# A change to a kernel

A Trainium2 kernel in Tile. Each change is traced through the code before it is run; then its result is given, and at the end why.

## The inputs

The reference program's inputs, by name, type and shape:

~~~text
L0_attn_x: float32 [4, 1024, 256]
L0_attn_norm_scale: float32 [256]
L0_attn_w_in: float32 [256, 1024]
L0_attn_conv_w: float32 [4, 1, 512]
L0_attn_conv_b: float32 [512]
L0_attn_A_log: float32 [512, 16]
L0_attn_D: float32 [512]
L0_attn_w_xproj: float32 [512, 48]
L0_attn_w_dt: float32 [16, 512]
L0_attn_b_dt: float32 [512]
L0_attn_w_out: float32 [512, 256]
L0_ffn_norm_weight: float32 [256]
L0_ffn_router_w: float32 [8, 256]
L0_ffn_sw1: float32 [256, 1024]
L0_ffn_sb1: float32 [1024]
L0_ffn_sw2: float32 [1024, 256]
L0_ffn_sb2: float32 [256]
L0_ffn_ew1: float32 [8, 256, 1024]
L0_ffn_eb1: float32 [8, 1024]
L0_ffn_ew2: float32 [8, 1024, 256]
L0_ffn_eb2: float32 [8, 256]
~~~

## The kernel

This version passes the check below.

~~~python
from contextlib import ExitStack
import concourse.bass as bass
import concourse.tile as tile
from concourse import mybir
from concourse.masks import make_identity
from concourse._compat import with_exitstack
F32 = mybir.dt.float32
AF = mybir.ActivationFunctionType
ALU = mybir.AluOpType
AX = mybir.AxisListType
P = 128
NSEQ, SEQ, D = 4, 1024, 256
DI = 2 * D
N = 16
R = 16
K = 4
H = 1024
E = 8
TOPK = 2
CHUNKS = [(512, 512)] * NSEQ
LEN, FIRST = {}, {}
for _b, _lens in enumerate(CHUNKS):
    for _c, _len in enumerate(_lens):
        LEN[_b, _c], FIRST[_b, _c] = _len, sum(_lens[:_c])
MAXC = max(LEN.values())
KD = D // P
KB = DI // P
HB = H // P
QUAD = 32
NPROJ = 4 * QUAD
CW, CB, CD, CDT, CA = 0, K, K + 1, K + 2, K + 3
NCHAN = K + 3 + N
SHARED = E
BS = P
TOKENS = NSEQ * SEQ
CAP = TOKENS
BLOCKS, _so_far = {}, 0
for (_b, _c), _len in LEN.items():
    _rows = (_b * SEQ + FIRST[_b, _c] + _len) * TOPK // BS
    _goal = _rows + E // 2 if _rows == TOKENS * TOPK // BS else max(_rows - (E - 3 if not _so_far else E // 2), 0)
    BLOCKS[_b, _c], _so_far = _goal - _so_far, _goal
_sure = 0
for (_b, _c), _len in list(LEN.items())[:-1]:
    _rows = (_b * SEQ + FIRST[_b, _c] + _len) * TOPK // BS
    _sure = min(_sure + BLOCKS[_b, _c], max(_rows - (E - 1), 0))
AT_END = TOKENS * TOPK // BS + E - 1 - _sure
NB = max(AT_END, *BLOCKS.values())
WEIGHT, TOKEN, W = D, D + 1, D + 2
STRIDE = CAP + BS
NS = BS + E * STRIDE
I32, U32 = mybir.dt.int32, mybir.dt.uint32
BF16 = mybir.dt.bfloat16
@with_exitstack
def mamba_moe_kernel(
    ctx: ExitStack,
    tc: tile.TileContext,
    x: bass.AP,
    norms: bass.AP,
    w_in: bass.AP,
    chan: bass.AP,
    w_xproj: bass.AP,
    w_dt: bass.AP,
    w_out: bass.AP,
    router: bass.AP,
    b1: bass.AP,
    b2: bass.AP,
    sw1: bass.AP,
    sw2: bass.AP,
    ew1: bass.AP,
    ew2: bass.AP,
    out: bass.AP,
):
    nc = tc.nc
    const = ctx.enter_context(tc.tile_pool(name="const", bufs=1))
    small = ctx.enter_context(tc.tile_pool(name="small", bufs=2))
    one = ctx.enter_context(tc.tile_pool(name="one", bufs=1))
    two = ctx.enter_context(tc.tile_pool(name="two", bufs=2))
    wide = ctx.enter_context(tc.tile_pool(name="wide", bufs=3))
    hid = ctx.enter_context(tc.tile_pool(name="hid", bufs=4))
    dram = ctx.enter_context(tc.tile_pool(name="dram", bufs=2, space=bass.MemoryType.DRAM))
    ps_mix = ctx.enter_context(tc.tile_pool(name="ps_mix", bufs=3, space=bass.MemoryType.PSUM))
    ps_da = ctx.enter_context(tc.tile_pool(name="ps_da", bufs=2, space=bass.MemoryType.PSUM))
    ps_up = ctx.enter_context(tc.tile_pool(name="ps_up", bufs=2, space=bass.MemoryType.PSUM))
    ps_dn = ctx.enter_context(tc.tile_pool(name="ps_dn", bufs=1, space=bass.MemoryType.PSUM))
    def load_x(b, c):
        first, n = FIRST[b, c], LEN[b, c]
        t = two.tile([P, n // P, D], F32, tag="x", name=f"x_{b}_{c}", bufs=3)
        nc.sync.dma_start(t, x[b, first : first + n, :].rearrange("(t p) d -> p t d", p=P))
        return t
    first_x = load_x(0, 0)
    norms_sb = const.tile([P, 2, KD], F32, tag="norms", name="norms_sb")
    nc.sync.dma_start(norms_sb, norms)
    w_in_sb = const.tile([P, KD, 2 * DI], F32, tag="w_in", name="w_in_sb")
    for half in (slice(0, DI), slice(DI, 2 * DI)):
        nc.sync.dma_start(w_in_sb[:, :, half], w_in[:, half].rearrange("(k p) m -> p k m", p=P))
    chan_sb = const.tile([P, KB, NCHAN], F32, tag="chan", name="chan_sb")
    nc.sync.dma_start(chan_sb, chan.rearrange("(k p) m -> p k m", p=P))
    w_xp_sb = const.tile([P, KB, NPROJ], F32, tag="w_xp", name="w_xp_sb")
    nc.gpsimd.memset(w_xp_sb[:, :, R:QUAD], 0.0)
    for start, of in ((0, slice(0, R)),) + tuple((q * QUAD, slice(R, R + 2 * N)) for q in (1, 2, 3)):
        part = w_xproj[:, of].rearrange("(k p) m -> p k m", p=P)
        nc.sync.dma_start(w_xp_sb[:, :, start : start + part.shape[2]], part)
    w_dt_sb = const.tile([R, DI], F32, tag="w_dt", name="w_dt_sb")
    nc.sync.dma_start(w_dt_sb, w_dt)
    w_out_sb = const.tile([P, KB, D], F32, tag="w_out", name="w_out_sb")
    nc.sync.dma_start(w_out_sb, w_out.rearrange("(k p) m -> p k m", p=P))
    router_sb = const.tile([P, KD, E], F32, tag="router", name="router_sb")
    nc.sync.dma_start(router_sb, router.rearrange("(k p) e -> p k e", p=P))
    b2_sb = const.tile([E + 1, D], F32, tag="b2", name="b2_sb")
    nc.sync.dma_start(b2_sb, b2)
    ident = const.tile([P, P], F32, tag="ident", name="ident")
    make_identity(nc, ident)
    pick = const.tile([P, QUAD], BF16, tag="pick", name="pick")
    picked = one.tile([P, QUAD], F32, tag="o", name="picked")
    nc.vector.tensor_tensor(
        picked, ident[:, QUAD : 2 * QUAD], ident[:, 2 * QUAD : 3 * QUAD], ALU.add
    )
    nc.vector.tensor_tensor(pick, picked, ident[:, 3 * QUAD :], ALU.add)
    before = const.tile([P, E, E], F32, tag="before", name="before")
    nc.gpsimd.memset(before, 1.0)
    nc.gpsimd.affine_select(
        out=before,
        in_=before,
        pattern=[[1, E], [-1, E]],
        compare_op=ALU.is_gt,
        fill=0.0,
        base=0,
        channel_multiplier=0,
    )
    upper = const.tile([P, P], F32, tag="upper", name="upper")
    ones = const.tile([P, P], F32, tag="ones", name="ones")
    nc.gpsimd.memset(ones, 1.0)
    nc.gpsimd.memset(upper, 1.0)
    nc.gpsimd.affine_select(
        out=upper, in_=upper, pattern=[[1, P]], compare_op=ALU.is_gt, fill=0.0, base=0,
        channel_multiplier=-1,
    )
    count = max(NB, CAP // BS + 1)
    steps_i = one.tile([P, count], I32, tag="o", name="steps_i")
    nc.gpsimd.iota(steps_i, pattern=[[1, count]], base=0, channel_multiplier=0)
    steps = const.tile([P, count], F32, tag="steps", name="steps")
    nc.vector.tensor_copy(steps, steps_i)
    starts = const.tile([P, E], F32, tag="starts", name="starts")
    nc.vector.tensor_scalar(starts, steps[:, 0:E], float(STRIDE), float(BS), ALU.mult, ALU.add)
    full_at = const.tile([P, CAP // BS + 1], F32, tag="full_at", name="full_at")
    nc.vector.tensor_scalar(full_at, steps[:, 0 : CAP // BS + 1], float(BS), None, ALU.mult)
    a_sb = chan_sb[:, :, CA : CA + N]
    nc.scalar.activation(a_sb, a_sb, AF.Exp)
    nc.vector.tensor_scalar(a_sb, a_sb, -1.0, None, ALU.mult)
    state = const.tile([P, KB, N], F32, tag="state", name="state")
    eps = const.tile([P, 1], F32, tag="eps", name="eps")
    nc.vector.memset(eps, 1e-5)
    halos = const.tile([P, 2, KB, K - 1], F32, tag="halo", name="halos")
    rows_of = dram.tile([NS, W], F32, tag="rows", name="rows", bufs=1)
    sums_of = dram.tile([P + TOKENS, D], F32, tag="sums", name="sums", bufs=1)
    empty = const.tile([P, W], F32, tag="empty", name="empty")
    nc.gpsimd.memset(empty, 0.0)
    nc.gpsimd.iota(
        empty[:, TOKEN : TOKEN + 1].bitcast(I32), pattern=[[1, 1]], base=0, channel_multiplier=1
    )
    def fill():
        nc.sync.dma_start(rows_of[0:BS, :], empty)
        nc.sync.dma_start(sums_of[0:P, :], empty[:, 0:D])
    def rsqrt(v, name, engine=nc.gpsimd):
        shape = list(v.shape)
        half = small.tile(shape, I32, tag="half", name=f"half_{name}")
        nc.vector.tensor_scalar(half, v.bitcast(I32), 1, None, ALU.logical_shift_right)
        y = small.tile(shape, F32, tag="root", name=f"root_{name}")
        nc.vector.tensor_scalar(y.bitcast(I32), half, -1.0, float(0x5F3759DF), ALU.mult, ALU.add)
        t = small.tile(shape, F32, tag="nt", name=f"nt_{name}")
        for _ in range(3):
            engine.tensor_tensor(t, y, y, ALU.mult)
            engine.tensor_tensor(t, t, v, ALU.mult)
            engine.tensor_scalar(t, t, -0.5, 1.5, ALU.mult, ALU.add)
            engine.tensor_tensor(y, y, t, ALU.mult)
        return y
    def stats(src, mv, tiles, name):
        for t in range(tiles.start, tiles.stop):
            st = small.tile([P, 6], F32, tag="bnst", name=f"bnst_{name}_{t}")
            nc.vector.bn_stats(st, src[:, t, :])
            nc.vector.bn_aggr(mv[:, t, :], st)
    def to_channels(hn, which, dst, name):
        for k in range(KD):
            pt = ps_mix.tile([P, hn.shape[1] * P], F32, tag="mix", name=f"pt_{name}_{k}")
            for t in range(hn.shape[1]):
                nc.tensor.transpose(
                    pt[:, t * P : (t + 1) * P], hn[:, t, k * P : (k + 1) * P], ident
                )
            yield
            nc.scalar.activation(
                dst[:, k, :], pt, AF.Identity, scale=norms_sb[:, which, k : k + 1]
            )
    def scaled(src, scale, mean, dst, name):
        tiles = src.shape[1]
        shift = small.tile([P, tiles], F32, tag="shift", name=f"shift_{name}")
        nc.gpsimd.tensor_tensor(shift, mean, scale, ALU.mult)
        nc.gpsimd.tensor_scalar(shift, shift, -1.0, 0.0, ALU.mult, ALU.add)
        for t in range(tiles):
            nc.scalar.activation(
                dst[:, t, 0:D], src[:, t, :], AF.Identity,
                bias=shift[:, t : t + 1], scale=scale[:, t : t + 1],
            )
    xs_in, gates, scans, channels, routes = {(0, 0): first_x}, {}, {}, {}, {}
    chunks = list(LEN)
    def planned(b, c):
        return AT_END if (b, c) == chunks[-1] else BLOCKS[b, c]
    shared_left = []
    sofar_of, done_of, taken_from, blocks_over = [], [], [], []
    def front(b, c):
        s = f"{b}_{c}"
        TC, TT = LEN[b, c], LEN[b, c] // P
        x_sb = xs_in[b, c]
        alone = (b, c) == chunks[0]
        hn = two.tile([P, TT, D], F32, tag="rowset", name=f"hn1_{s}")
        ms = small.tile([P, TT], F32, tag="ms", name=f"ms_{s}")
        for t in range(TT):
            nc.scalar.activation(
                hn[:, t, :], x_sb[:, t, :], AF.Square, accum_out=ms[:, t : t + 1]
            )
        nc.scalar.activation(ms, ms, AF.Identity, bias=eps, scale=1.0 / D)
        rstd = rsqrt(ms, f"r1_{s}", nc.vector if alone else nc.gpsimd)
        for _ in range(3):
            yield
        for t in range(TT):
            nc.scalar.activation(
                hn[:, t, :], x_sb[:, t, :], AF.Identity, scale=rstd[:, t : t + 1]
            )
        yield
        hT = two.tile([P, KD, TC], F32, tag="hT", name=f"hT_{s}")
        yield from to_channels(hn, 0, hT, f"n1_{s}")
        yield
        def projected(m):
            pi = ps_mix.tile([P, TC], F32, tag="mix", name=f"pi_{s}_{m}")
            for k in range(KD):
                nc.tensor.matmul(
                    pi, lhsT=w_in_sb[:, k, m * P : (m + 1) * P], rhs=hT[:, k, :],
                    start=(k == 0), stop=(k == KD - 1),
                )
            return pi
        def gate():
            res = one.tile([P, KB, TC], F32, tag="res", name=f"res_{s}")
            for m in range(KB):
                pi = projected(KB + m)
                yield
                nc.scalar.copy(res[:, m, :], pi)
                yield
            gates[b, c] = res
            if (b, c) == chunks[-1]:
                nc.scalar.activation(res, res, AF.Silu)
        xs = two.tile([P, KB, TC], F32, tag="xs", name=f"xs_{s}")
        for k in range(KB):
            pi, xk = projected(k), xs[:, k, :]
            yield
            nc.scalar.activation(
                xk, pi, AF.Identity,
                bias=chan_sb[:, k, CB : CB + 1], scale=chan_sb[:, k, CW + K - 1 : CW + K],
            )
            if c + 1 < len(CHUNKS[b]):
                nc.scalar.copy(halos[:, c % 2, k, :], pi[:, TC - (K - 1) :])
            for back in range(1, K):
                tap = chan_sb[:, k, CW + K - 1 - back : CW + K - back]
                nc.vector.scalar_tensor_tensor(
                    xk[:, back:], pi[:, 0 : TC - back], tap, xk[:, back:], ALU.mult, ALU.add
                )
            if alone:
                nc.scalar.activation(xk, xk, AF.Silu)
            yield
        if c > 0:
            halo = halos[:, (c - 1) % 2]
            come = one.tile([P, KB, K - 1], F32, tag="come", name=f"come_{s}")
            part = one.tile([P, KB, K - 1], F32, tag="come1", name=f"come1_{s}")
            for back in range(K - 1, 0, -1):
                to = come if back == K - 1 else part
                nc.gpsimd.tensor_tensor(
                    to[:, :, 0:back], halo[:, :, K - 1 - back :],
                    chan_sb[:, :, CW + K - 1 - back : CW + K - back].to_broadcast([P, KB, back]),
                    ALU.mult,
                )
                if back < K - 1:
                    nc.gpsimd.tensor_tensor(
                        come[:, :, 0:back], come[:, :, 0:back], part[:, :, 0:back], ALU.add
                    )
            nc.gpsimd.tensor_tensor(xs[:, :, 0 : K - 1], xs[:, :, 0 : K - 1], come, ALU.add)
            yield
            yield
        place = chunks.index((b, c))
        if place:
            gate_before = gates[chunks[place - 1]]
            nc.scalar.activation(gate_before, gate_before, AF.Silu)
        if not alone:
            nc.scalar.activation(xs, xs, AF.Silu)
        pp = ps_mix.tile([NPROJ, TC], F32, tag="mix", name=f"pp_{s}")
        for k in range(KB):
            nc.tensor.matmul(
                pp, lhsT=w_xp_sb[:, k, :], rhs=xs[:, k, :], start=(k == 0), stop=(k == KB - 1)
            )
        parts = two.tile([NPROJ, TC], BF16, tag="parts", name=f"parts_{s}")
        yield
        proj = one.tile([R, TC], F32, tag="proj", name=f"proj_{s}")
        nc.scalar.copy(proj, pp[0:R, :])
        nc.scalar.copy(parts, pp)
        left = ps_mix.tile([NPROJ, TC], F32, tag="mix", name=f"left_{s}")
        low = slice(2 * QUAD, NPROJ)
        nc.vector.tensor_tensor(left[low, :], pp[low, :], parts[low, :], ALU.subtract)
        yield
        nc.scalar.copy(parts[low, :], left[low, :])
        low = slice(3 * QUAD, NPROJ)
        nc.vector.tensor_tensor(parts[low, :], left[low, :], parts[low, :], ALU.subtract)
        delta = two.tile([P, KB, TC], F32, tag="delta", name=f"delta_{s}")
        y = two.tile([P, KB, TC], F32, tag="y", name=f"y_{s}")
        for k in range(KB):
            pz = ps_mix.tile([P, TC], F32, tag="mix", name=f"pz_{s}_{k}")
            nc.tensor.matmul(
                pz, lhsT=w_dt_sb[:, k * P : (k + 1) * P], rhs=proj, start=True, stop=True
            )
            yield
            bdt = chan_sb[:, k, CDT : CDT + 1]
            dk = delta[:, k, :]
            e = two.tile([P, TC], F32, tag="e", name=f"e_{s}_{k}")
            nc.scalar.activation(e, pz, AF.Abs, bias=bdt)
            if alone:
                nc.vector.tensor_scalar(dk, pz, bdt, 0.0, ALU.add, ALU.max)
                tc.keep_in_program_order(nc.scalar.activation(e, e, AF.Exp, scale=-1.0))
                yk = y[:, k, :]
                nc.vector.tensor_scalar(yk, e, 1.0, None, ALU.add)
                nc.vector.scalar_tensor_tensor(e, yk, 1.0, e, ALU.subtract, ALU.subtract)
                nc.vector.tensor_tensor(dk, dk, e, ALU.subtract)
                continue
            nc.scalar.activation(dk, pz, AF.Relu, bias=bdt)
            nc.scalar.activation(e, e, AF.Exp, scale=-1.0)
            u = ps_mix.tile([P, TC], F32, tag="mix", name=f"u_{s}_{k}")
            nc.scalar.activation(u, e, AF.Identity, bias=1.0)
            nc.scalar.activation(y[:, k, :], e, AF.Identity, bias=1.0)
            yield
            nc.vector.scalar_tensor_tensor(e, u, 1.0, e, ALU.subtract, ALU.subtract)
            nc.gpsimd.tensor_tensor(dk, dk, e, ALU.subtract)
        nc.scalar.activation(y, y, AF.Ln)
        for blocks in [slice(k, k + 1) for k in range(KB)] if alone else [slice(0, KB)]:
            db, xb = delta[:, blocks, :], xs[:, blocks, :]
            engine = nc.vector if alone else nc.gpsimd
            engine.tensor_tensor(db, db, y[:, blocks, :], ALU.add)
            yield
            for k in range(blocks.start, blocks.stop):
                nc.scalar.activation(
                    y[:, k, :], xs[:, k, :], AF.Identity, scale=chan_sb[:, k, CD : CD + 1]
                )
            engine.tensor_tensor(xb, xb, db, ALU.mult)
        scans[b, c] = (xs, delta, y, parts, gate)
        yield
    def over_partitions(step, row):
        b, c, n = step
        TC = LEN[b, c]
        pb = ps_mix.tile([P, TC], F32, tag="mix", name=f"pb_{b}_{c}_{row}")
        nc.tensor.matmul(
            pb, lhsT=pick[:, row : row + 1].to_broadcast([P, P]), rhs=scans[b, c][3],
            start=True, stop=True,
        )
        return pb
    on_pool = KB - 1
    def inputs(step, pb):
        b, c, n = step
        xs, TC = scans[b, c][0], LEN[b, c]
        copy = two.tile([P, TC], F32, tag="b", name=f"b_{b}_{c}_{n}")
        nc.scalar.copy(copy, pb)
        hs = wide.tile([P, KB, TC], F32, tag="s", name=f"hs_{b}_{c}_{n}")
        nc.vector.tensor_tensor(
            hs[:, 0:on_pool, :], xs[:, 0:on_pool, :],
            pb.unsqueeze(1).to_broadcast([P, on_pool, TC]), ALU.mult,
        )
        nc.gpsimd.tensor_tensor(hs[:, on_pool, :], xs[:, on_pool, :], copy, ALU.mult)
        return hs
    def scan(step, hs, of):
        b, c, n = step
        delta, TC = scans[b, c][1], LEN[b, c]
        for k in of:
            da = ps_da.tile([P, TC], F32, tag="da", name=f"da_{b}_{c}_{n}_{k}")
            nc.scalar.activation(
                da, delta[:, k, :], AF.Exp, scale=chan_sb[:, k, CA + n : CA + n + 1]
            )
            nc.vector.tensor_tensor_scan(
                hs[:, k, :], da, hs[:, k, :], 0.0 if c == 0 else state[:, k, n : n + 1],
                ALU.mult, ALU.add,
            )
    def keep(step, hs):
        b, c, n = step
        if c + 1 < len(CHUNKS[b]):
            nc.scalar.copy(state[:, :, n : n + 1], hs[:, :, LEN[b, c] - 1 : LEN[b, c]])
    def outputs(step, hs, pb):
        b, c, n = step
        y = scans[b, c][2]
        nc.vector.tensor_tensor(hs, hs, pb.unsqueeze(1).to_broadcast([P, KB, LEN[b, c]]), ALU.mult)
        nc.gpsimd.tensor_tensor(y, y, hs, ALU.add)
    def tail(b, c):
        s = f"{b}_{c}"
        TC, TT = LEN[b, c], LEN[b, c] // P
        at = P + b * SEQ + FIRST[b, c]
        own_sums = sums_of[at : at + TC, :]
        x_sb, res, y = xs_in.pop((b, c)), gates.pop((b, c)), scans.pop((b, c))[2]
        if (b, c) == chunks[-1]:
            for k in range(KB):
                nc.vector.tensor_tensor(y[:, k, :], y[:, k, :], res[:, k, :], ALU.mult)
        else:
            nc.gpsimd.tensor_tensor(y, y, res, ALU.mult)
            for _ in range(3):
                yield
        summed = two.tile([P, TT, D], F32, tag="rowset", name=f"summed_{s}")
        mv = small.tile([P, TT, 2], F32, tag="mv", name=f"mv_{s}")
        for half in range(2):
            po = ps_mix.tile([P, TT // 2, D], F32, tag="mix", name=f"po_{s}_{half}")
            for i in range(TT // 2):
                t = half * TT // 2 + i
                for k in range(KB):
                    nc.tensor.matmul(
                        po[:, i, :], lhsT=y[:, k, t * P : (t + 1) * P], rhs=w_out_sb[:, k, :],
                        start=(k == 0), stop=(k == KB - 1),
                    )
            yield
            two_of = slice(half * TT // 2, (half + 1) * TT // 2)
            nc.vector.scalar_tensor_tensor(
                summed[:, two_of, :], x_sb[:, two_of, :], 2.0, po, ALU.mult, ALU.add
            )
            stats(summed, mv, two_of, s)
            yield
        var = small.tile([P, 2, TT], F32, tag="var", name=f"var_{s}")
        nc.gpsimd.tensor_scalar(var[:, 0, :], mv[:, :, 1], 1.0, 1e-5, ALU.mult, ALU.add)
        nc.gpsimd.tensor_scalar(var[:, 1, :], var[:, 0, :], 1e-8, 0.0, ALU.mult, ALU.add)
        nc.gpsimd.tensor_tensor(var[:, 1, :], var[:, 1, :], mv[:, :, 1], ALU.add)
        rstd = rsqrt(var, f"l1_{s}")
        for _ in range(3):
            yield
        hn = one.tile([P, TT, W], F32, tag="hn2", name=f"hn2_{s}")
        nc.gpsimd.iota(
            hn[:, :, TOKEN : TOKEN + 1].bitcast(I32), pattern=[[P, TT], [1, 1]],
            base=at, channel_multiplier=1,
        )
        scaled(summed, rstd[:, 1, :], mv[:, :, 0], hn, f"n2_{s}")
        yield
        yield
        while shared_left:
            yield
        shared_left.extend(range(TC // BS))
        x1T = one.tile([P, KD, TC], F32, tag="x1T", name=f"x1T_{s}")
        yield from to_channels(hn, 1, x1T, f"n2_{s}")
        pr = ps_mix.tile([P, MAXC], F32, tag="mix", name=f"pr_{s}")
        few = [P, TT, E]
        ends_at = [0]
        def part(*shape):
            n = 1
            for d in shape:
                n *= d
            t = pr[:, ends_at[0] : ends_at[0] + n]
            ends_at[0] += n
            return t if len(shape) == 1 else t.rearrange("p (a b) -> p a b", a=shape[0])
        logits, probs2, taken, rank = (part(TT, E) for _ in range(4))
        den, flat = part(TT), part(max(TT * E, planned(b, c)) * E)
        for t in range(TT):
            for k in range(KD):
                nc.tensor.matmul(
                    logits[:, t, :],
                    lhsT=x1T[:, k, t * P : (t + 1) * P],
                    rhs=router_sb[:, k, :],
                    start=(k == 0), stop=(k == KD - 1),
                )
        scaled(summed, rstd[:, 0, :], mv[:, :, 0], summed, f"l1_{s}")
        nc.scalar.dma_start(own_sums.rearrange("(t p) d -> p t d", p=P), summed)
        yield
        probs = small.tile(few, F32, tag="probs", name=f"probs_{s}")
        nc.scalar.activation(probs, logits, AF.Sigmoid)
        nc.scalar.activation(probs2, logits, AF.Sigmoid)
        full = [P, TT, E, E]
        other = probs2.unsqueeze(2).to_broadcast(full)
        own = probs.unsqueeze(3).to_broadcast(full)
        ahead = one.tile(full, F32, tag="ahead", name=f"ahead_{s}")
        tie = flat[:, 0 : TT * E * E].rearrange("p (t e f) -> p t e f", t=TT, e=E)
        nc.vector.tensor_tensor(ahead, other, own, ALU.is_gt)
        nc.vector.tensor_tensor(tie, other, own, ALU.is_equal)
        nc.vector.tensor_tensor(tie, tie, before.unsqueeze(1).to_broadcast(full), ALU.mult)
        nc.vector.tensor_tensor(ahead, tie, ahead, ALU.add)
        nc.vector.tensor_reduce(rank, ahead, AX.X, ALU.add)
        nc.vector.scalar_tensor_tensor(taken, rank, float(TOPK), probs, ALU.is_lt, ALU.mult)
        both = one.tile(few, F32, tag="both", name=f"both_{s}")
        nc.vector.tensor_scalar(both, rank, float(TOPK), None, ALU.is_lt)
        nc.vector.tensor_reduce(den, taken, AX.X, ALU.add)
        rden = small.tile([P, TT], F32, tag="rden", name=f"rden_{s}")
        nc.vector.tensor_scalar(rden, den, 1e-6, None, ALU.add)
        nc.vector.reciprocal(rden, rden)
        comb = one.tile([P, TT, E + 1], F32, tag="comb", name=f"comb_{s}")
        nc.gpsimd.memset(comb[:, :, E : E + 1], 1.0)
        nc.vector.tensor_tensor(
            comb[:, :, 0:E], taken, rden.unsqueeze(2).to_broadcast(few), ALU.mult
        )
        mine = one.tile([P, TOPK, TT, E], F32, tag="mine", name=f"mine_w_{s}")
        for i in range(TOPK):
            nc.vector.scalar_tensor_tensor(
                mine[:, i], rank, float(i), comb[:, :, 0:E], ALU.is_equal, ALU.mult
            )
        weights = one.tile([P, TOPK, TT], F32, tag="weights", name=f"weights_{s}")
        nc.vector.tensor_reduce(weights, mine, AX.X, ALU.add)
        sofar = two.tile([P, TT + 1, E], F32, tag="sofar", name=f"sofar_{s}")
        if sofar_of:
            nc.gpsimd.tensor_copy(sofar[:, 0, :], sofar_of[-1])
        else:
            nc.gpsimd.memset(sofar[:, 0, :], 0.0)
        sofar_of.append(sofar[:, TT, :])
        for t in range(TT):
            nc.gpsimd.tensor_tensor(sofar[:, t + 1, :], sofar[:, t, :], both[:, t, :], ALU.add)
        yield
        pc = ps_mix.tile([E + 1, TC], F32, tag="mix", name=f"pc_{s}")
        for t in range(TT):
            nc.tensor.transpose(pc[:, t * P : (t + 1) * P], comb[:, t, :], ident)
        combT = one.tile([E + 1, TC], F32, tag="combT", name=f"combT_{s}")
        nc.scalar.copy(combT, pc)
        channels[b, c] = (x1T, combT)
        yield from by_expert(b, c, hn, rank, weights, both, sofar, part, flat)
    def by_expert(b, c, hn, rank, weights, both, sofar, part, flat):
        s = f"{b}_{c}"
        TT, blocks, last_chunk = LEN[b, c] // P, planned(b, c), (b, c) == chunks[-1]
        few = [P, TT, E]
        place = part(TT + 1, E)
        nc.tensor.matmul(place, lhsT=ones, rhs=sofar, start=True, stop=False)
        nc.tensor.matmul(place[:, 0:TT, :], lhsT=upper, rhs=both, start=False, stop=True)
        yield
        counts = place[:, TT, :]
        row = one.tile(few, F32, tag="row", name=f"row_{s}")
        nc.vector.tensor_tensor(
            row, place[:, 0:TT, :], starts.unsqueeze(1).to_broadcast(few), ALU.add
        )
        mine = one.tile([P, TOPK, TT, E], F32, tag="mine", name=f"mine_{s}")
        for i in range(TOPK):
            nc.vector.scalar_tensor_tensor(
                mine[:, i], rank, float(i), row, ALU.is_equal, ALU.mult
            )
        to = two.tile([P, TOPK, TT], I32, tag="to", name=f"to_{s}")
        with nc.allow_low_precision("integers"):
            nc.vector.tensor_reduce(to, mine, AX.X, ALU.add)
        scatters = []
        def scatter(i):
            nc.gpsimd.tensor_copy(hn[:, :, WEIGHT : WEIGHT + 1], weights[:, i, :].unsqueeze(2))
            for t in range(TT):
                ins = nc.gpsimd.indirect_dma_start(
                    rows_of[:, :],
                    bass.IndirectOffsetOnAxis(to[:, i, t : t + 1].bitcast(U32), 0),
                    hn[:, t, :], None,
                ).ins
                for other in scatters:
                    tc.declare_no_dep(ins, other, reason="no two choices share a row")
                for other in taken_from:
                    tc.declare_no_dep(ins, other, reason="rows behind those of full blocks")
                scatters.append(ins)
        if last_chunk:
            gaps = one.tile([P, E], I32, tag="gaps", name="gaps")
            nc.vector.tensor_tensor(gaps, counts, starts, ALU.add)
            for e in range(E):
                where = nc.sync.value_load(gaps[0:1, e : e + 1], min_val=BS, max_val=NS - BS)
                ins = nc.sync.dma_start(rows_of[bass.ds(where, BS), :], empty).ins
                for other in taken_from + scatters:
                    tc.declare_no_dep(ins, other, reason="rows behind those of any token")
                scatters.append(ins)
        if not blocks:
            scatter(0)
            yield
            scatter(1)
            routes[b, c] = (scatters, None)
            return
        if not done_of:
            done_of.append(one.tile([P, E], F32, tag="done", name="done"))
            nc.gpsimd.memset(done_of[0], 0.0)
        done = done_of[0]
        levels = [P, E, CAP // BS]
        over = one.tile(levels, F32, tag="ahead", name=f"over_{s}")
        level = full_at[:, 0 : CAP // BS] if last_chunk else full_at[:, 1:]
        nc.vector.tensor_tensor(
            over, counts.unsqueeze(2).to_broadcast(levels),
            level.unsqueeze(1).to_broadcast(levels), ALU.is_gt if last_chunk else ALU.is_ge,
        )
        there = one.tile([P, E], F32, tag="there", name=f"there_{s}")
        nc.vector.tensor_reduce(there, over, AX.X, ALU.add)
        nc.gpsimd.tensor_tensor(there, there, done, ALU.subtract)
        ee = one.tile([P, E, E], F32, tag="ee", name=f"ee_{s}")
        nc.gpsimd.tensor_tensor(ee, before, there.unsqueeze(1).to_broadcast([P, E, E]), ALU.mult)
        scatter(0)
        yield
        scatter(1)
        base, ends, first, whose, first_of = part(E), part(E), part(E), part(blocks), part(blocks)
        there_is = one.tile([P, blocks], F32, tag="there_is", name=f"there_is_{s}")
        nc.vector.tensor_reduce(base, ee, AX.X, ALU.add)
        nc.vector.tensor_tensor(ends, base, there, ALU.add)
        be = [P, blocks, E]
        past = one.tile(be, F32, tag="ahead", name=f"past_{s}")
        of = flat[:, 0 : blocks * E].rearrange("p (a b) -> p a b", a=blocks)
        step = steps[:, 0:blocks]
        nc.vector.tensor_tensor(
            past, step.unsqueeze(2).to_broadcast(be), ends.unsqueeze(1).to_broadcast(be), ALU.is_ge
        )
        nc.vector.tensor_reduce(whose, past, AX.X, ALU.add)
        nc.vector.tensor_tensor(
            of, whose.unsqueeze(2).to_broadcast(be),
            steps[:, 0:E].unsqueeze(1).to_broadcast(be), ALU.is_equal,
        )
        nc.vector.tensor_tensor(first, done, base, ALU.subtract)
        firsts = one.tile([P, E], F32, tag="firsts", name=f"firsts_{s}")
        nc.vector.scalar_tensor_tensor(firsts, first, float(BS), starts, ALU.mult, ALU.add)
        nc.vector.tensor_tensor(of, of, firsts.unsqueeze(1).to_broadcast(be), ALU.mult)
        nc.vector.tensor_reduce(first_of, of, AX.X, ALU.add)
        nc.vector.tensor_scalar(there_is, whose, float(E), float(BS), ALU.is_lt, ALU.mult)
        nc.vector.tensor_tensor(there_is, step, there_is, ALU.mult)
        plan = two.tile([P, 2, blocks], I32, tag="plan", name=f"plan_{s}")
        nc.vector.tensor_scalar(plan[:, 0, :], whose, float(E - 1), None, ALU.min)
        nc.vector.tensor_tensor(plan[:, 1, :], first_of, there_is, ALU.add)
        if not last_chunk:
            nc.vector.tensor_scalar(first, base, -1.0, float(blocks), ALU.mult, ALU.add)
            worked = one.tile([P, E], F32, tag="firsts", name=f"worked_{s}")
            nc.vector.scalar_tensor_tensor(worked, first, 0.0, there, ALU.max, ALU.min)
            nc.gpsimd.tensor_tensor(done, done, worked, ALU.add)
        else:
            over = one.tile([P, 1], I32, tag="over", name="blocks_over")
            nc.vector.tensor_scalar(
                over, ends[:, E - 1 :], float(-BLOCKS[b, c]), 0.0, ALU.add, ALU.max
            )
            blocks_over.append(over)
        routes[b, c] = (scatters, plan)
    units = []
    for b, c in chunks:
        units += [(b, c, SHARED, j) for j in range(LEN[b, c] // BS)]
        units += [(b, c, None, j) for j in range(BLOCKS[b, c])]
    half = HB // 2
    last = len(units)
    at_end = [(*chunks[-1], None, j) for j in range(BLOCKS[chunks[-1]], AT_END)]
    def ready(u):
        b, c, e, j = units[u]
        return (b, c) in (routes if e is None else channels)
    def key(u):
        b, c, e, j = units[u]
        return b, c, e if e is not None else -1 - j
    held = {}
    def need(u, layer):
        if u >= last:
            return None
        b, c, e, j = units[u]
        if e is None and not ready(u):
            return None
        w = held.setdefault(key(u), {})
        if layer not in w:
            if e is None and not w:
                plan = routes[b, c][1]
                who = nc.sync.value_load(plan[0:1, 0, j : j + 1], min_val=0, max_val=E - 1)
                w["of"] = bass.ds(who, 1)
            shared, routed, k, m = (sw1, ew1, KD, H) if layer == "w1" else (sw2, ew2, HB, D)
            w[layer] = two.tile([P, k, m], F32, tag=layer, name=f"{layer}_{u}")
            if e is None:
                src = routed[w["of"]].rearrange("e (k p) m -> p (e k) m", p=P)
                bias = b1[:, w["of"], :].rearrange("p e k -> p (e k)")
            else:
                src = shared.rearrange("(k p) m -> p k m", p=P)
                bias = b1[:, SHARED, :]
            if layer == "w1":
                w["b"] = small.tile([P, HB], F32, tag="wb", name=f"wb_{u}", bufs=3)
                nc.sync.dma_start(w["b"], bias)
            nc.sync.dma_start(w[layer], src)
        return w[layer]
    blocks_in, rows_in = {}, {}
    evictions = []
    def load_rows(u):
        if u >= last or units[u][2] is not None or u in blocks_in or not ready(u):
            return
        b, c, e, j = units[u]
        scatters, plan = routes[b, c]
        first = nc.sync.value_load(plan[0:1, 1, j : j + 1], min_val=0, max_val=NS - BS)
        xb = two.tile([P, W], F32, tag="xb", name=f"xb_{u}", bufs=5)
        ins = nc.sync.dma_start(xb, rows_of[bass.ds(first, BS), :]).ins
        for scatter in scatters:
            tc.add_manual_dep(
                ins, scatter.name,
                mybir.DependencyInfo(mybir.DependencyClass.Sync, mybir.DependencyReason.DATA),
                reason="rows of any scatter",
            )
        taken_from.append(ins)
        blocks_in[u] = xb
    def rows_T(u):
        if u >= last or u in rows_in or not ready(u):
            return
        b, c, e, j = units[u]
        if e is not None:
            rows_in[u] = channels[b, c][0][:, :, j * BS : (j + 1) * BS]
            return
        load_rows(u)
        xb = blocks_in[u]
        xT = two.tile([P, KD, BS], F32, tag="xT", name=f"xT_{u}")
        pt = ps_up.tile([P, KD, BS], F32, tag="up", name=f"pbt_{u}")
        for k in range(KD):
            nc.tensor.transpose(pt[:, k, :], xb[:, k * P : (k + 1) * P], ident)
        def evict():
            for k in range(KD):
                nc.scalar.activation(
                    xT[:, k, :], pt[:, k, :], AF.Identity, scale=norms_sb[:, 1, k : k + 1]
                )
        evictions.append(evict)
        rows_in[u] = xT
    def up(u, hidden):
        rows_T(u)
        evict_all()
        w, xT = need(u, "w1"), rows_in.pop(u)
        wb = held[key(u)]["b"]
        for h in range(2):
            pu = ps_up.tile([P, half, BS], F32, tag="up", name=f"pu_{u}_{h}")
            for i in range(half):
                for k in range(KD):
                    at = (h * half + i) * P
                    nc.tensor.matmul(
                        pu[:, i, :], lhsT=w[:, k, at : at + P], rhs=xT[:, k, :],
                        start=(k == 0), stop=(k == KD - 1),
                    )
            def evict(h=h, pu=pu):
                t = hid.tile([P, half, BS], F32, tag="h", name=f"h_{u}_{h}")
                for i in range(half):
                    m = h * half + i
                    nc.scalar.activation(t[:, i, :], pu[:, i, :], AF.Relu, bias=wb[:, m : m + 1])
                hidden.append(t)
            evictions.append(evict)
            yield
            evict_all()
    def evict_all():
        while evictions:
            evictions.pop(0)()
    shared_rows, pending = {}, []
    def down(u, hidden):
        b, c, e, j = units[u]
        w = need(u, "w2")
        pd = ps_dn.tile([P, D], F32, tag="dn", name=f"pd_{u}")
        for h in range(2):
            for i in range(half):
                m = h * half + i
                nc.tensor.matmul(
                    pd, lhsT=hidden[h][:, i, :], rhs=w[:, m, :],
                    start=(m == 0), stop=(m == HB - 1 and e is None),
                )
            yield
            evict_all()
        if e is not None:
            nc.tensor.matmul(
                pd, lhsT=channels[b, c][1][:, j * BS : (j + 1) * BS], rhs=b2_sb,
                start=False, stop=True,
            )
            shared_left.pop()
            if j % 2 == 0:
                shared_rows[b, c] = one.tile([P, 2, D], F32, tag="rs", name=f"rs_{u}")
            rs = shared_rows[b, c]
            nc.scalar.copy(rs[:, j % 2, :], pd)
            if j % 2:
                first = P + b * SEQ + FIRST[b, c] + (j - 1) * BS
                def add():
                    nc.gpsimd.dma_start(
                        sums_of[first : first + 2 * BS, :].rearrange("(t p) d -> p t d", p=P),
                        rs, accum_op=ALU.add,
                    )
                pending.append(add)
            return
        xb = blocks_in.pop(u)
        rb = two.tile([P, D], F32, tag="rb", name=f"rb_{u}", bufs=3)
        nc.scalar.activation(rb, pd, AF.Copy, scale=xb[:, WEIGHT : WEIGHT + 1])
        def add():
            nc.gpsimd.indirect_dma_start(
                sums_of[:, :],
                bass.IndirectOffsetOnAxis(xb[:, TOKEN : TOKEN + 1].bitcast(U32), 0),
                rb, None, compute_op=ALU.add,
            )
        pending.append(add)
    def moe():
        hidden = {}
        for u in range(last):
            if u not in hidden:
                while not ready(u):
                    while pending:
                        pending.pop(0)()
                    yield False
                hidden[u] = []
                for _ in up(u, hidden[u]):
                    yield True
            for v in range(u + 1, u + 3):
                need(v, "w1")
            if u + 1 < last and ready(u + 1):
                hidden[u + 1] = []
                for _ in up(u + 1, hidden[u + 1]):
                    yield True
            evict_all()
            need(u + 3, "w1")
            for v in range(u, u + 2):
                need(v, "w2")
            rows_T(u + 2)
            while pending:
                pending.pop(0)()
            for _ in down(u, hidden.pop(u)):
                yield True
            need(u + 2, "w2")
            load_rows(u + 3)
            load_rows(u + 4)
        while pending:
            pending.pop(0)()
    def finish():
        many = SEQ // P
        tags = ["xs", "delta", "y"]
        for i in range(NSEQ):
            o = two.tile([P, many, D], F32, tag=tags[i % 3], name=f"o_{i}")
            rows = sums_of[P + i * SEQ : P + (i + 1) * SEQ, :]
            nc.sync.dma_start(o, rows.rearrange("(t p) d -> p t d", p=P))
            mv = small.tile([P, many, 2], F32, tag="mv2", name=f"mv2_{i}")
            stats(o, mv, slice(0, many), f"l2_{i}")
            var = small.tile([P, many], F32, tag="var2", name=f"var2_{i}")
            nc.scalar.activation(var, mv[:, :, 1], AF.Identity, bias=eps)
            scaled(o, rsqrt(var, f"l2_{i}"), mv[:, :, 0], o, f"l2_{i}")
            nc.scalar.dma_start(
                out[i, :, :].rearrange("(t p) d -> p t d", p=P), o
            )
    order = [(b, c, n) for b, c in chunks for n in range(N)]
    beside, work = [], moe()
    at_once = 0.85
    def advance(count):
        for _ in range(count):
            if not next(work, False):
                return False
        return True
    def side():
        for g in list(beside):
            if next(g, "end") == "end":
                beside.remove(g)
    owed = 0.0
    def other_work(share):
        nonlocal owed
        owed += at_once * share
        while owed >= 1.0:
            owed = owed - 1.0 if advance(1) else 0.0
    for _ in front(*chunks[0]):
        pass
    xs_in[chunks[1]] = load_x(*chunks[1])
    fill()
    hs, late = inputs(order[0], over_partitions(order[0], 0)), None
    for i, step in enumerate(order):
        b, c, n = step
        place = chunks.index((b, c))
        more = i + 1 < len(order)
        for k in range(KB):
            if k == 0 and more and n + 1 < N:
                over_b = over_partitions(order[i + 1], n + 1)
            if k == KB // 2:
                over_c = over_partitions(step, N + n)
                if more and n + 1 == N:
                    over_b = over_partitions(order[i + 1], 0)
            scan(step, hs, [k])
            if k == 0 and late is not None:
                keep(*late[0:2])
            if k == KB // 2 - 1:
                if late is not None:
                    outputs(*late)
                    if n == 0:
                        beside.append(tail(*chunks[place - 1]))
                if n == 0 and place + 1 < len(chunks):
                    beside.append(front(*chunks[place + 1]))
                if n == 3:
                    beside.append(scans[b, c][4]())
                if n == N // 2 and place + 2 < len(chunks):
                    xs_in[chunks[place + 2]] = load_x(*chunks[place + 2])
                side()
            if k == KB - 1:
                late = (step, hs, over_c)
                if more:
                    hs = inputs(order[i + 1], over_b)
                side()
            other_work(LEN[b, c] / MAXC)
    keep(*late[0:2])
    outputs(*late)
    beside.append(tail(*chunks[-1]))
    working = True
    while working or beside:
        working = next(work, None) is not None
        advance(1)
        side()
    left = nc.values_load(blocks_over[0][0:1, 0:1], min_val=0, max_val=len(at_end))
    with tc.If(left > 0):
        first, last = last, last + len(at_end)
        units += at_end
        for u in range(first, last):
            hidden = []
            for _ in up(u, hidden):
                pass
            for _ in down(u, hidden):
                pass
            while pending:
                pending.pop(0)()
    finish()
def kernel(**inputs):
    import numpy as np
    import concourse.bacc as bacc
    from concourse.bass_utils import run_bass_kernel_spmd as run
    a = {k: np.asarray(v) for k, v in inputs.items()}
    m = {k[len("L0_attn_") :]: v for k, v in a.items() if k.startswith("L0_attn_")}
    f = {k[len("L0_ffn_") :]: v for k, v in a.items() if k.startswith("L0_ffn_")}
    def column(v):
        return v.reshape(-1, 1)
    arrays = {
        "x": m["x"],
        "norms": np.stack([m["norm_scale"], f["norm_weight"]]).reshape(2, KD, P).transpose(2, 0, 1),
        "w_in": m["w_in"],
        "chan": np.concatenate(
            [
                m["conv_w"].reshape(K, DI).T,
                column(m["conv_b"]),
                column(m["D"]),
                column(m["b_dt"]),
                m["A_log"],
            ],
            axis=1,
        ),
        "w_xproj": m["w_xproj"],
        "w_dt": m["w_dt"],
        "w_out": m["w_out"],
        "router": f["router_w"].T,
        "b1": np.concatenate([f["eb1"], f["sb1"].reshape(1, H)]).reshape(E + 1, HB, P).transpose(2, 0, 1),
        "b2": np.concatenate([f["eb2"], f["sb2"].reshape(1, D)]),
        "sw1": f["sw1"],
        "sw2": f["sw2"],
        "ew1": f["ew1"],
        "ew2": f["ew2"],
    }
    arrays = {f"in_{k}": np.ascontiguousarray(v) for k, v in arrays.items()}
    nc = bacc.Bacc("TRN2", target_bir_lowering=False, num_devices=1)
    args = [
        nc.dram_tensor(k, v.shape, mybir.dt.from_np(v.dtype), kind="ExternalInput").ap()
        for k, v in arrays.items()
    ]
    out = nc.dram_tensor("out", (NSEQ, SEQ, D), F32, kind="ExternalOutput").ap()
    with tile.TileContext(nc) as tc:
        mamba_moe_kernel(tc, *args, out)
    r = run(nc, [arrays], core_ids=[0])
    return r.results[0]["out"]
~~~

## The check

Each version is built for the chip and then run in the instruction-level simulator with its race detector on. The run must end, and the outputs must be finite and agree with the reference within bounds. A version can fail by a data race, a semaphore race, a deadlock, NaN or inf, wrong values, a read of memory that it has not written, or a refusal by the build. The simulator fills memory that was never written with NaN and refuses most reads of bytes that still belong to an earlier tile. Tile gives a tile its slot at its first write; tiles of one tag take their slots in the order in which the code first writes them, while other ready work may be reordered; a deadlock over slots is found when the kernel is built.

## Change 1, to the kernel above

~~~diff
--- before.py
+++ after.py
@@ -316,6 +316,8 @@
             yield
             bdt = chan_sb[:, k, CDT : CDT + 1]
             dk = delta[:, k, :]
+            nc.scalar.activation(dk, pz, AF.Softplus, bias=bdt)
+            continue
             e = two.tile([P, TC], F32, tag="e", name=f"e_{s}_{k}")
             nc.scalar.activation(e, pz, AF.Abs, bias=bdt)
             if alone:
~~~

### Trace

1. The diff has one hunk, in `front`, inside `for k in range(KB)` after `yield`, `bdt` and `dk`. It adds `nc.scalar.activation(dk, pz, AF.Softplus, bias=bdt)`, which reads a [128, 512] fp32 PSUM tile `pz` (tag "mix") and `chan_sb` column CDT, and writes `delta[:, k, :]`. It also adds `continue`, which makes the rest of the body unreachable for every k: the tag "e" tiles, the `u` PSUM tiles, the writes of `y[:, k, :]` and one `yield`. No semaphores, shapes or indices are edited by hand.

2. Operands of the new activation. `pz` is 512 fp32 = 2048 bytes, one bank, and ScalarE may read PSUM. `dk` is SBUF fp32, [128, 512]. `bdt` is a [128, 1] SBUF pointer, a legal bias. `chan_sb` is loaded by DMA at the start, and `pz` is written by its matmul with `start=True, stop=True`. Memory and shape are in order. Whether `Softplus` is in an available activation table is not settled: the Trainium skill's page on ScalarE names several functions and ends with an ellipsis, so a refusal at that point is possible but not shown.

3. Does `delta` have all its writers? For k = 0, 1, 2, 3 the new line writes `delta[:, 0, :]` to `delta[:, 3, :]`, 4 × 512 elements per partition, so the whole [128, 4, 512] tile is covered. Its later reader, `engine.tensor_tensor(db, db, y[:, blocks, :], ALU.add)`, finds `db` written. This side closes.

4. Waits that leave with the skipped block. The uses of "e" and `u` vanish together, so no wait is left on an absent producer. The "mix" ring of 3 loses `u_{s}_{k}`, and each `pz` is still read by ScalarE and freed afterwards. One yield fewer per k in the non-alone case only shifts pacing, with `side()` calling each generator through `next`. No slot cycle follows from this.

5. Who now writes `y`? The tile is made by `y = two.tile([P, KB, TC], F32, tag="y", ...)`. In the old body the alone branch wrote it with `nc.vector.tensor_scalar(yk, e, 1.0, None, ALU.add)`, and the other branch with `nc.scalar.activation(y[:, k, :], e, AF.Identity, bias=1.0)`. Both lie after the new `continue`. At chunk (0, 0), trips k = 0 to 3 now perform no write of `y`.

6. Next after the loop stands `nc.scalar.activation(y, y, AF.Ln)`, unchanged and outside the loop. It reads all 4 × 512 elements per partition of `y_0_0`. Could another line fill `y` first? The line `nc.scalar.activation(y[:, k, :], xs[:, k, :], AF.Identity, scale=chan_sb[:, k, CD : CD + 1])` comes after both the Ln and the addition into `db`. `outputs` comes later still. `finish` uses tag "y" for `o_1`... resolved: `tags[i % 3]` gives "y" to i = 2, so `o_2`, written at the very end. So nothing writes `y_0_0` before the Ln.

7. What do those bytes hold? For chunk (0, 0), `y_0_0` is the first tile of tag "y", and its first write is the Ln's own output. The operand read by that same instruction has no earlier writer under that name, and memory never written holds NaN in the simulator. For chunk (1, 0) (third use of two buffers) the slot would hold the bytes of `y_0_0`, an earlier tile's data. Every chunk has the fault.

8. What follows if the read were let through? Ln of NaN yields NaN in `y`, then `db` = softplus + NaN for each block, then `xb` becomes `xs * db`, and the scan carries it to the output. This is the downstream symptom of the same unwritten read, so it comes after it. Even with finite bytes, Softplus plus an unrelated logarithm would be a wrong delta.

9. Later code: `y` is overwritten with D·xs after the addition, so the tail's inputs have a writer; the damage passes through `delta` and `xs` only. The race question closes: Tile still tracks Ln, the add and the overwrite on the one tile.

10. Weighing. The unwritten read of `y` at `AF.Ln` is certain on every schedule, from the first chunk on. NaN in `delta` is its consequence, and a refusal over `Softplus` is possible but not supported by a printed line. The forecast is a failure by reading a tile that was never written.

Verdict before the run: it reads memory that it has not written, or goes out of bounds (chance of passing: 2 in 100).

### Result

The version read memory that it had not written, or went out of bounds.

~~~text
RuntimeError: Attempt to read data for sbuf tensor y_0_0_238 (id: 39) accessed memory that's uninitialized
~~~

## Trying a fix

Steps 5 to 7 found it: `y_0_0` in the message is the tile that `AF.Ln` reads in `front(0, 0)` after the `continue` removed its writers. The suffix 238 and id 39 are labels. Softplus completes delta, so both Ln and the addition of `y` to `db` must go.

~~~diff
--- before.py
+++ after.py
@@ -337,9 +337,7 @@
             nc.vector.scalar_tensor_tensor(e, u, 1.0, e, ALU.subtract, ALU.subtract)
             nc.gpsimd.tensor_tensor(dk, dk, e, ALU.subtract)
-        nc.scalar.activation(y, y, AF.Ln)
         for blocks in [slice(k, k + 1) for k in range(KB)] if alone else [slice(0, KB)]:
             db, xb = delta[:, blocks, :], xs[:, blocks, :]
             engine = nc.vector if alone else nc.gpsimd
-            engine.tensor_tensor(db, db, y[:, blocks, :], ALU.add)
             yield
             for k in range(blocks.start, blocks.stop):
~~~

`delta[:, k, :]` then holds the whole softplus, and the first write of `y` is its product of `xs` and D, before any reader. No slot or tile is added. The remaining risk is `AF.Softplus` itself: the simulator may refuse it, or give it another accuracy. The message proves nothing on the simulator or the accuracy there, since the old Ln depended on no Softplus and may have run first. Chance of passing: 50 in 100.

The patched version passed the check.

The run confirms that the check accepts `AF.Softplus` at this place and finds the outputs within bounds; the patched version was not run on a chip. The patch cures the fault and adds no order: the reader and the second term of the old sum are gone, and Softplus stays in all four trips. It gives up nothing of the change. The old body after `continue` remains as unreachable code that could be deleted. The run did not test either removal alone.

## Why change 1 failed

The rule comes from the check: most reads of SBUF that nothing has written are refused, this one by `AF.Ln` among them. Before the change, both branches of the loop filled `y` with 1 + e for all four k, and the data dependence placed `AF.Ln` behind those writes. A dependence can order a reader only behind a writer that exists.

A chip would be harmed too, by the code: the logarithm of leftover bytes is added to `delta`, and `delta` drives the scan (not run).

The trace in hindsight. The forecast before the first run was right. Steps 5 and 6 decided it: the writers of `y` lie behind the `continue`, and no other line fills the tile before the Ln. The doubt in step 2 about `Softplus` is settled for this check by the patched version, which keeps it in every chunk and passes. The second fault named in step 8, an unrelated logarithm added to an already complete softplus, is absent from the patched version because the addition of `y` left together with the Ln.

To carry over. When a shortcut such as `continue` replaces a computation inside a loop, list every tile that the skipped lines wrote and look for readers that remain, in the loop or after it; here `y` was written there as a scratch operand for the later Ln, which the shortcut had made needless.
